# A change to a kernel

A Trainium2 kernel in raw Bass. Each change is traced through the code before it is run; then its result is given, and at the end why.

## The inputs

From the reference program:

~~~python
kernel_name = 'mk_lm_tower_d2_tok_ids512_r4_11baf3'
~~~

The reference program's inputs, by name, type and shape:

~~~text
x: int32 [8, 256]
L0_tok_embed_matrix: float32 [50257, 128]
L0_attn_qkv_w: float32 [384, 128]
L0_attn_qkv_b: float32 [384]
L0_attn_out_w: float32 [128, 128]
L0_attn_out_b: float32 [128]
L0_ffn_Wr: float32 [128, 8]
L0_ffn_br: float32 [8]
L0_ffn_W1: float32 [8, 128, 512]
L0_ffn_b1: float32 [8, 512]
L0_ffn_W2: float32 [8, 512, 128]
L0_ffn_b2: float32 [8, 128]
L1_attn_ln0_w: float32 [128]
L1_attn_ln0_b: float32 [128]
L1_attn_ln1_w: float32 [128, 8]
L1_attn_ln1_b: float32 [128, 8]
L1_attn_qw: float32 [128, 256]
L1_attn_qb: float32 [256]
L1_attn_kw: float32 [128, 256]
L1_attn_kb: float32 [256]
L1_attn_vw: float32 [128, 1024]
L1_attn_vb: float32 [1024]
L1_attn_w1: float32 [1024, 512]
L1_attn_b1: float32 [512]
L1_attn_w2: float32 [512, 128]
L1_attn_b2: float32 [128]
L1_ffn_router_w: float32 [8, 128]
L1_ffn_w_gate: float32 [8, 128, 256]
L1_ffn_w_up: float32 [8, 128, 256]
L1_ffn_w_down: float32 [8, 256, 128]
~~~

## The kernel

This version passes the check below. Parts that the changes do not touch are left out, as marked.

~~~python
from contextlib import ExitStack
import numpy as np
import concourse.bass as bass
from concourse import mybir
F32 = mybir.dt.float32
F32R = mybir.dt.float32r
BF16 = mybir.dt.bfloat16
I32 = mybir.dt.int32
U32 = mybir.dt.uint32
ALU = mybir.AluOpType
ACT = mybir.ActivationFunctionType
AX = mybir.AxisListType.X
P = 128
B, L, D = 8, 256, 128
N = B * L
# ... lines 16 to 20 left out
E, K = 8, 2
F0 = 512
CAP = 640
FT = F0 // P
CT = CAP // P
H1, A1 = 8, 32
G1 = 2
F1 = 512
HE = 256
HT = HE // P
REG = N
TILES2 = N * K // P + E
SPARE = TILES2 * P - 2 * REG
XW = D + 2
EPS = 1e-5
ZW = 2048
NPAIR = TILES2 // 2
CH = 4
BIG = 1.0e6
class Steps:
    def __init__(self, sem, names, ahead=4):
        self.sem, self.names, self.ahead, self.next = sem, list(names), ahead, 0
    def step(self, name):
        assert self.names[self.next] == name, (self.names[self.next], name)
        self.next = (self.next + 1) % len(self.names)
        return self.sem, 1
    def at(self, rnd, name):
        return self.sem, len(self.names) * (rnd + self.ahead) + self.names.index(name) + 1
    def start(self, eng):
        eng.sem_inc(self.sem, len(self.names) * self.ahead)
# ... lines 51 to 62 stand in the diff
                    stage(t - lag, p, (t - lag) // turn)
            else:
                stage(j * turn + (t - lag), p, j + (t - lag) // turn)
    for t in range(first):
        time(t)
    with eng.Fori(0, turns) as j:
        for t in range(first, first + turn):
            time(t, j)
    for t in range(first + turn * turns, rounds + most):
        time(t)
def layouts(i):
    def c(x):
        return np.ascontiguousarray(x)
    return {
        "ids": c(i["x"].reshape(NT, P).T),
        "embed": c(i["L0_tok_embed_matrix"]),
        "wqkv": c(i["L0_attn_qkv_w"].reshape(H0, 3, C0, D).transpose(3, 1, 0, 2).reshape(D, 3 * D)),
        "bqkv": c(i["L0_attn_qkv_b"].reshape(H0, 3, C0).transpose(1, 0, 2).reshape(1, 3 * D)),
        "bv": c(i["L0_attn_qkv_b"].reshape(H0, 3, C0)[:, 2].reshape(D)),
        "wo": c(i["L0_attn_out_w"].T),
        "bo": c(i["L0_attn_out_b"]),
        "wr1": c(i["L0_ffn_Wr"]),
        "br": c(i["L0_ffn_br"]),
        "w1e": c(i["L0_ffn_W1"].transpose(1, 0, 2)),
        "b1e": c(i["L0_ffn_b1"].reshape(E, FT, P).transpose(2, 0, 1)),
        "w2e": c(i["L0_ffn_W2"].reshape(E, FT, P, D).transpose(2, 0, 1, 3)),
        "b2e": c(i["L0_ffn_b2"]),
        "ln0_w": c(i["L1_attn_ln0_w"].reshape(D, 1)),
        "ln0_b": c(i["L1_attn_ln0_b"].reshape(D, 1)),
        "ln1_w": c(i["L1_attn_ln1_w"]),
# ... lines 93 to 107 left out
def lm_tower(nc, a, out):
    with ExitStack() as ctx:
# ... lines 110 to 121 left out
        ps = ctx.enter_context(nc.psum_tensor("ps", [P, 8, 512], F32))
        ident = sb("ident", [P, P])
        before = sb("before", [P, P], BF16)
        ones_bf = sb("ones_bf", [P, P], BF16)
        causal = sb("causal", [P, P])
        zeros = sb("zeros", [P, ZW])
# ... lines 128 to 189 left out
        mask = sb("mask", [P, L])
# ... lines 191 to 258 left out
        q_bd1 = sb1("q_bd1", [P, 2, G1, 4, L])
# ... lines 260 to 285 left out
        pool_const = sem("pool_const")
# ... lines 287 to 295 left out
        PA_POOL = steps("pa_pool", ["rstd eps", "rstd", "residual"])
# ... lines 297 to 300 left out
        PA_PE = steps("pa_pe", ["xT"] + [f"k{g}" for g in range(G0)] + [f"q{g}" for g in range(G0)]
                      + ["v"] + [f"scores{g}" for g in range(G0)])
        PB_DVE = steps("pb_dve", ["rden", "cn"])
        PB_ACT = steps("pb_act", ["mT"] + [f"exp{g}" for g in range(G0)] + ["pv", "cT"])
        PB_PE = steps("pb_pe", ["maxT"] + [f"scores{g}" for g in range(G0)] + ["pv", "ct", "cT", "out"])
        PR_DVE = steps("pr_dve", ["residual", "stats0", "stats1", "mean0", "mean1", "xs0", "xs1", "xsT", "logits",
                                  "top0", "top1", "idx0", "idx1", "idx f", "neg top", "pos", "counts"])
        PR_ACT = steps("pr_act", ["z0", "z1", "top0", "top1"])
        PR_PE = steps("pr_pe", ["xsT", "logits", "pos"])
        PR_POOL = steps("pr_pool", ["rstd eps", "rstd"] + [f"onehot{i}" for i in range(4)]
                        + ["chosen", "over", "pos base", "pos over", "picked0", "picked1", "row ids"])
        PF_DVE = steps("pf_dve", ["pair", "slot", "pair eps", "keep", "slot u", "kept", "kept sum", "kept eps",
                                  "rkept", "gate"])
        PF_POOL = steps("pf_pool", ["sent"])
        ld_xe = [sem("ld_xe0"), sem("ld_xe1")]
        scattered_y1 = [sem("scattered_y1_0"), sem("scattered_y1_1")]
# ... lines 317 to 323 left out
        EX_POOL = steps("ex_pool", ["sent"])
# ... lines 325 to 327 left out
        l1_const = sem("l1_const")
# ... lines 329 to 337 left out
        QB_PE = steps("qb_pe", [f"s{n}" for n in range(6)] + [f"o{n}" for n in range(6)])
        QB_DVE = steps("qb_dve", [f"s{n}" for n in (1, 2, 4, 5)]
                       + [x for n, (_, hs) in enumerate(OUTS) for x in [f"r{n}"] + [f"o{n}{i}" for i in range(len(hs))]]
# ... lines 341 to 346 left out
        QC_ACT = steps("qc_act", [f"f{n}" for n in range(4)])
        QR_PE = steps("qr_pe", ["xsT", "logits", "pos"])
        QR_DVE = steps("qr_dve", ["b2", "h3", "stats0", "stats1", "mean0", "mean1", "xs0", "xs1", "xsT", "logits",
# ... lines 350 to 354 left out
        QF_POOL = steps("qf_pool", ["sent"])
# ... lines 356 to 382 left out
        def zeros_in(buffers):
            return sum(-(-buf.shape[0] * buf.shape[1] // P // ZW) for buf in buffers)
        def zero(sp, buffers, done):
            sent = 0
            for buf in buffers:
                flat = buf.rearrange("(p r) x -> p (r x)", p=P)
                for c in range(0, flat.shape[1], ZW):
                    n = min(ZW, flat.shape[1] - c)
                    sp.dma_start(flat[:, c:c + n], zeros[:, 0:n]).then_inc(done, 16)
                    sent += 16
                    sp.wait_ge(done, sent)
        @block.sync
        def _(sp):
# ... lines 396 to 403 left out
            sp.wait_ge(pool_const, 2)
# ... lines 405 to 408 left out
                sp.dma_start(dst, src).then_inc(ld_we, 16)
                sp.wait_ge(ld_we, 16 * (n + 1))
            for n, (dst, src) in enumerate(W1):
                sp.dma_start(dst, src).then_inc(ld_w1, 16)
                sp.wait_ge(ld_w1, 16 * (n + 1))
            zero(sp, (xe2,), zeroed2)
        N_ZERO1, N_ZERO2 = 16 * zeros_in((xe1, y1)), 16 * zeros_in((xe2,))
        N_W0 = 7 * 16
        @block.gpsimd
        def _(pool):
            for s in (PG_POOL, PA_POOL, PR_POOL, PF_POOL, EX_POOL, QA_POOL, QB_POOL, QR_POOL, QF_POOL):
                s.start(pool)
            pool.memset(ident[:], 0.0).then_inc(pool_const, 1)
            pool.memset(zeros[:], 0.0).then_inc(pool_const, 1)
            pool.wait_ge(pool_const, 2)
            pool.affine_select(out=ident[:], in_=ident[:], compare_op=ALU.not_equal, fill=1.0, base=0,
                               pattern=[[-1, P]], channel_multiplier=1).then_inc(pool_const, 1)
            pool.memset(half_neg[:], -0.5).then_inc(pool_const, 1)
            pool.memset(eps[:], EPS).then_inc(pool_const, 1)
            pool.iota(iota_i[:, 0:E], [[1, E]], base=0, channel_multiplier=0).then_inc(pool_const, 1)
            pool.iota(iota_i[:, 8:16], [[CAP, E]], base=0, channel_multiplier=0).then_inc(pool_const, 1)
            pool.iota(iota_i[:, 16:24], [[REG, E]], base=0, channel_multiplier=0).then_inc(pool_const, 1)
            pool.iota(iota_i[:, 32:64], [[P, NT], [N, K]], base=-K * N,
                      channel_multiplier=1).then_inc(pool_const, 1)
            pool.iota(tiny[:, 0:1], [[0, 1]], base=0, channel_multiplier=1).then_inc(pool_const, 1)
            pool.memset(before[:], 1.0).then_inc(pool_const, 1)
            pool.memset(causal[:], 1.0).then_inc(pool_const, 1)
            pool.wait_ge(pool_const, 12)
            pool.affine_select(out=before[:], in_=before[:], compare_op=ALU.is_gt, fill=0.0, base=0,
# ... lines 438 to 446 stand in the diff
                s.start(dve)
            dve.memset(w_rep[:], 0.0).then_inc(dve_const, 1)
            dve.memset(b_rep[:], 0.0).then_inc(dve_const, 1)
            dve.memset(one[:], 1.0).then_inc(dve_const, 1)
            dve.memset(ones_bf[:], 1.0).then_inc(dve_const, 1)
            dve.memset(v_ext[:], 1.0).then_inc(dve_const, 1)
            dve.memset(counts[:], 0.0).then_inc(dve_const, 1)
            dve.memset(q_bd[:].bitcast(F32), 0.0).then_inc(dve_const, 1)
            dve.wait_ge(pool_const, 10)
            dve.tensor_copy(expert_no[:], iota_i[:, 0:E]).then_inc(dve_const, 1)
            dve.tensor_copy(slot_base1[:, 0], iota_i[:, 8:16]).then_inc(dve_const, 1)
            dve.tensor_copy(slot_base2[:, 0], iota_i[:, 16:24]).then_inc(dve_const, 1)
            dve.tensor_copy(row_id[:].rearrange("p t k -> p (t k)"), iota_i[:, 32:64]).then_inc(dve_const, 1)
            dve.tensor_scalar(tiny[:, 1:2], tiny[:, 0:1], 48, None, ALU.bitwise_and).then_inc(dve_const, 1)
            dve.tensor_scalar(tiny[:, 2:3], tiny[:, 0:1], H0 - 1, None, ALU.bitwise_and).then_inc(dve_const, 1)
            dve.wait_ge(dve_const, 13)
            dve.tensor_scalar(lo_rows[:, 0:1], tiny[:, 1:2], 32.0, None, ALU.is_equal).then_inc(dve_const, 1)
            dve.tensor_scalar(lo_rows[:, 1:2], tiny[:, 1:2], 16.0, None, ALU.is_equal).then_inc(dve_const, 1)
            dve.tensor_copy(head_of[:], tiny[:, 2:3]).then_inc(dve_const, 1)
            dve.wait_ge(dve_const, 16)
            dve.tensor_scalar(head_eq[:], expert_no[:], head_of[:], None, ALU.is_equal).then_inc(dve_const, 1)
            dve.wait_ge(dve_const, 17)
            dve.tensor_copy(head_rows[:], head_eq[0:2 * H0].unsqueeze(2).broadcast_to([2 * H0, H0, P]))\
               .then_inc(dve_const, 1)
            dve.wait_ge(ld_w0, N_W0)
            for x in range(2):
                for dst, src in ((w_rep, wqkv), (b_rep, bqkv)):
                    rows = dst[:, x].rearrange("p g (q r) -> p (g q) r", q=2)
                    for r in range(3):
# ... lines 476 to 484 left out
        def _(pe):
# ... lines 486 to 493 left out
            pe.wait_ge(pool_const, POOL_CONSTS)
        @block.scalar
        def _(act):
# ... lines 497 to 499 left out
        def route(pool, own, dve_steps, b, p, cap, base):
# ... lines 501 to 510 left out
            if cap is not None:
# ... lines 512 to 518 left out
            if cap is not None:
# ... lines 520 to 536 left out
        def scattered(pool, p, u, own, done):
            pool.wait_ge(done[p], 16 * ST * K * (u + 1))
            pool.sem_inc(*own.step("sent"))
# ... lines 540 to 547 left out
        def norm_rows(dve, own, pool_steps, send_steps, b, p, rows):
            dve.wait_ge(*pool_steps.at(b, "rstd"))
            dve.wait_ge(*send_steps.at(b - 2, "sent"))
# ... lines 551 to 554 left out
        def choose(dve, own, b):
            dve.wait_ge(*own.at(b, "logits"))
# ... lines 557 to 581 left out
        def route_logits(pe, own, dve_steps, b, wr):
# ... lines 583 to 586 left out
            mm.then_inc(*own.step("logits"))
# ... lines 588 to 597 left out
        def _(pool):
            def gather(b, p, u):
                pool.wait_ge(*PA_DVE.at(b - 2, "xn1"))
                pool.wait_ge(*PA_POOL.at(b - 2, "residual"))
# ... lines 602 to 609 left out
            def norm_keys(b, p, u):
                pool.wait_ge(*PA_DVE.at(b, "mean1"))
                pool.tensor_tensor(rstd[:], mv[:, :, 1], eps[:], ALU.add).then_inc(*PA_POOL.step("rstd eps"))
                pool.wait_ge(*PA_POOL.at(b, "rstd eps"))
                pool.tensor_tensor(rstd[:], rstd[:], half_neg[:], ALU.pow).then_inc(*PA_POOL.step("rstd"))
            def residual(b, p, u):
                pool.wait_ge(embedded[p], 16 * ST * (u + 1))
                pool.tensor_tensor(h[:, bass.ds(b * ST, ST), :], emb[:, p],
                                   bo_bc[:].unsqueeze(1).broadcast_to([P, ST, D]), ALU.add)\
                    .then_inc(*PA_POOL.step("residual"))
            def norm_route(b, p, u):
# ... lines 621 to 626 left out
            def rows_of(b, p, u):
                route(pool, PR_POOL, PR_DVE, b, p, float(CAP), slot_base1)
            def send(b, p, u):
                pool.wait_ge(zeroed1, N_ZERO1)
                scatter(pool, b, p, PF_DVE, xe1, E * CAP, scattered1)
            def sent(b, p, u):
                scattered(pool, p, u, PF_POOL, scattered1)
            pool.wait_ge(ld_w0, N_W0)
            skewed(pool, [(norm_keys, 1), (norm_route, 3), (residual, 1), (gather, 0), (send, 4), (rows_of, 3),
                          (sent, 4)], B)
        @block.vector
        def _(dve):
# ... lines 639 to 646 left out
            def norm_keys(b, p, u):
                dve.wait_ge(*PA_POOL.at(b, "rstd"))
                for s in range(ST):
                    dve.tensor_scalar(xn[:, p, s], emb[:, p, s], mv[:, s, 0:1], rstd[:, s:s + 1],
                                      ALU.subtract, ALU.mult).then_inc(*PA_DVE.step(f"xn{s}"))
            def turned(b, p, u):
                dve.wait_ge(*PA_PE.at(b, "xT"))
                dve.tensor_copy(xT[:, p], ps[:, 0, 0:L]).then_inc(*PA_DVE.step("xT"))
            def keys(b, p, u):
# ... lines 656 to 669 left out
            def values(b, p, u):
# ... lines 671 to 675 left out
            def maxima(groups):
                def part(b, p, u):
                    for g in groups:
                        dve.wait_ge(*PA_PE.at(b, f"scores{g}"))
# ... lines 680 to 702 left out
            def residual(b, p, u):
                rows = h[:, bass.ds(b * ST, ST), :]
                dve.wait_ge(*PB_PE.at(b, "out"))
                dve.wait_ge(*PA_POOL.at(b, "residual"))
                dve.tensor_tensor(rows, ps[:, 7, L:2 * L].rearrange("p (s d) -> p s d", s=ST), rows, ALU.add)\
                   .then_inc(*PR_DVE.step("residual"))
                dve.wait_ge(*PR_DVE.at(b, "residual"))
                held(dve, held_dve, b)
                row_stats(dve, PR_DVE, b, [h[:, bass.ds(b * ST + s, 1), :] for s in range(ST)])
            def rows_norm(b, p, u):
                norm_rows(dve, PR_DVE, PR_POOL, PF_POOL, b, p, [h[:, bass.ds(b * ST + s, 1), :] for s in range(ST)])
            def rows_turned(b, p, u):
                dve.wait_ge(*PR_PE.at(b, "xsT"))
                dve.tensor_copy(xsT[:], ps[:, 7, 0:L]).then_inc(*PR_DVE.step("xsT"))
            def pick(b, p, u):
                dve.wait_ge(*PR_PE.at(b, "logits"))
                dve.tensor_tensor(lg[:], ps[:, 7, L:L + ST * E].rearrange("p (s e) -> p s e", s=ST),
                                  br_bc[:].unsqueeze(1).broadcast_to([P, ST, E]), ALU.add)\
                   .then_inc(*PR_DVE.step("logits"))
                choose(dve, PR_DVE, b)
            def placed(b, p, u):
                place(dve, PR_DVE, PR_PE, b, 0, 0)
            def finish(b, p, u):
# ... lines 726 to 738 left out
                dve.tensor_reduce(kept_sum[:], kept[:], AX, ALU.add).then_inc(*own.step("kept sum"))
                dve.wait_ge(*own.at(b, "kept sum"))
# ... lines 741 to 747 left out
            skewed(dve, [(stats_keys, 1), (residual, 3), (norm_keys, 1), (rows_norm, 3),
                         (turned, 1), (rows_turned, 3), (finish, 4), (keys, 1), (pick, 3), (queries, 1),
                         (values, 1), (maxima((0,)), 1), (contexts, 2), (maxima((1,)), 1), (placed, 3),
                         (maxima((2, 3)), 1),
                         (less_parts, 1)], B)
        @block.scalar
        def _(act):
            def high(name, x, groups):
                def part(b, p, u):
                    for g in groups:
                        act.wait_ge(*PA_PE.at(b, f"{name}{g | 1}"))
                        act.activation(hi_t[:, (1 - x) * G0 + g],
                                       ps[:, 1 + g // 2, (g % 2) * L:(g % 2 + 1) * L], ACT.Identity,
# ... lines 761 to 763 left out
            def maxima(b, p, u):
                act.wait_ge(*PB_PE.at(b, "maxT"))
                act.activation(mT[:], ps[0:2 * H0, 1, 0:L], ACT.Identity).then_inc(*PB_ACT.step("mT"))
            def exps(groups):
                def part(b, p, u):
                    for g in groups:
                        act.wait_ge(*PB_PE.at(b, f"scores{g}"))
# ... lines 771 to 775 left out
            def sums(b, p, u):
                act.wait_ge(*PB_PE.at(b, "pv"))
                act.activation(pv_sb[:].rearrange("p g t -> p (g t)"), ps[:, 7], ACT.Identity)\
                   .then_inc(*PB_ACT.step("pv"))
            def contexts(b, p, u):
                act.wait_ge(*PB_PE.at(b, "cT"))
                act.activation(cT[:], ps[:, 7, 0:L], ACT.Identity).then_inc(*PB_ACT.step("cT"))
            def weights(b, p, u):
# ... lines 784 to 790 left out
            skewed(act, [(maxima, 2), (exps((0, 1, 2)), 2), (high("k", 1, range(G0)), 1), (exps((3,)), 2), (high("q", 0, range(G0)), 1), (sums, 2), (weights, 3),
                         (contexts, 2)], B)
        @block.tensor
        def _(pe):
            def turn(b, p, u):
# ... lines 796 to 810 left out
            def values(b, p, u):
# ... lines 812 to 815 left out
            def row_scores(groups):
                def part(b, p, u):
                    for g in groups:
# ... lines 819 to 828 left out
                        mm.then_inc(*PA_PE.step(f"scores{g}"))
# ... lines 830 to 835 left out
            def scores(groups):
                def part(b, p, u):
                    for g in groups:
# ... lines 839 to 849 left out
                        mm.then_inc(*PB_PE.step(f"scores{g}"))
                return part
            def weigh(b, p, u):
                pe.wait_ge(*PB_ACT.at(b, "exp3"))
                pe.wait_ge(*PR_DVE.at(b - 1, "logits"))
# ... lines 855 to 874 left out
            def outputs(b, p, u):
# ... lines 876 to 882 left out
            def logits(b, p, u):
                route_logits(pe, PR_PE, PR_DVE, b, wr1)
            def places(b, p, u):
                if not isinstance(b, int) or b + 2 < B:
                    pe.wait_ge(*PA_DVE.at(b + 2, "v"))
                route_places(pe, PR_PE, PR_POOL, b, 0)
            skewed(pe, [(turn_max, 2), (scores((0, 1)), 2), (turn, 1), (scores((2,)), 2), (rows_turn, 3),
                        (project("k", 1, range(G0)), 1), (scores((3,)), 2), (logits, 3), (project("q", 0, range(G0)), 1), (values, 1),
                        (weigh, 2), (row_scores((0, 1)), 1), (turn_sums, 2), (row_scores((2,)), 1), (places, 3),
                        (turn_contexts, 2), (row_scores((3,)), 1), (outputs, 2)], B)
        N_SENT1 = 16 * ST * K * B // 2
        HALF = CAP // 2
        @block.sync
        def _(sp):
# ... lines 897 to 902 left out
            skewed(sp, [(load, 0)], E)
        @block.tensor
        def _(pe):
            pe.wait_ge(ld_w1, N_W1)
            pe.wait_ge(*PR_DVE.at(B - 1, "logits"))
# ... lines 908 to 912 left out
            pe.wait_ge(*PR_DVE.at(B - 1, "counts"))
            def turn(e, p, u):
# ... lines 915 to 941 left out
            skewed(pe, [(up, 1), (turn, 0), (down, 1)], E)
        @block.scalar
        def _(act):
# ... lines 945 to 952 left out
            skewed(act, [(up, 1)], E)
        @block.vector
        def _(dve):
            dve.wait_ge(ld_w1, N_W1)
            dve.wait_ge(b1_ready, 1)
            dve.tensor_tensor(b1_all[:], ps[:, 7, 0:4], b1[:], ALU.add).then_inc(l1_const, 1)
            dve.wait_ge(ld_we, N_WE)
            def turn(e, p, u):
# ... lines 961 to 966 left out
                dve.tensor_copy(xeT[:, p, 4 * P:], ps[:, 1, 0:P]).then_inc(*EX_TD.step("xT tail"))
            def down(e, p, u):
                b2 = b2e[:, bass.ds(e, 1)]
                dve.wait_ge(*EX_DD.at(e - 1, "dst"))
                dve.wait_ge(*EX_D.at(e, "down"))
                dve.tensor_tensor(yb[:, 0:4], ps[:, 6].rearrange("p (j d) -> p j d", j=4),
                                  b2.broadcast_to([P, 4, D]), ALU.add)\
                   .then_inc(*EX_DD.step("b2"))
                dve.wait_ge(*EX_D.at(e, "down tail"))
                dve.tensor_tensor(yb[:, 4:5], ps[:, 7:8, 0:D], b2, ALU.add)\
                   .then_inc(*EX_DD.step("b2 tail"))
                dve.wait_ge(*EX_DD.at(e, "b2 tail"))
                dve.wait_ge(*EX_POOL.at(e - 2, "sent"))
                dve.tensor_tensor(ye[:, p], yb[:], xe[:, p, :, D + 1:D + 2].broadcast_to([P, CT, D]),
                                  ALU.mult).then_inc(*EX_DD.step("weighted"))
                dve.tensor_scalar(dst_u[:, p], xe[:, p, :, D], float(K * N), None, ALU.add)\
                   .then_inc(*EX_DD.step("dst"))
            skewed(dve, [(turn, 0), (down, 1)], E)
        @block.gpsimd
        def _(pool):
            def send(e, p, u):
                pool.wait_ge(*EX_DD.at(e, "dst"))
                held(pool, held_pool, e)
                for j in range(CT):
                    pool.indirect_dma_start(
                        out=y1, out_offset=bass.IndirectOffsetOnAxis(ap=dst_u[:, p, j:j + 1], axis=0),
                        in_=ye[:, p, j], in_offset=None, bounds_check=K * N - 1, oob_is_err=False,
                    ).then_inc(scattered_y1[p], 16)
                pool.wait_ge(scattered_y1[p], 16 * CT * (u + 1))
# ... lines 996 to 1001 stand in the diff
                sp.wait_ge(scattered_y1[q], N_SENT_Y1)
            def load(b, p, u):
                sp.wait_ge(*QA_DVE.at(b - 2, "h2"))
                for k in range(K):
                    sp.dma_start(yy[:, p, k], y1.rearrange("(k t p) d -> k p t d", k=K, t=NT)
                                 [k][:, bass.ds(b * ST, ST), :]).then_inc(ld_yy[p], 16)
            skewed(sp, [(load, 0)], B)
        @block.gpsimd
        def _(pool):
            def norm_outputs(b, p, u):
                pool.wait_ge(*QB_DVE.at(b, "mean1"))
                pool.tensor_tensor(rstd_o[:], mv_o[:, :, 1], eps[:], ALU.add)\
                    .then_inc(*QB_POOL.step("rstd eps"))
                pool.wait_ge(*QB_POOL.at(b, "rstd eps"))
                pool.tensor_tensor(rstd_o[:], rstd_o[:], half_neg[:], ALU.pow).then_inc(*QB_POOL.step("rstd"))
            def norm_keys(name):
                def norm(b, p, u):
                    pool.wait_ge(*QA_DVE.at(b, name + "mean1"))
                    pool.tensor_tensor(rstd_a[:], mv_a[:, :, 1], eps[:], ALU.add)\
                        .then_inc(*QA_POOL.step(name + "rstd eps"))
                    pool.wait_ge(*QA_POOL.at(b, name + "rstd eps"))
                    pool.tensor_tensor(rstd_a[:], rstd_a[:], half_neg[:], ALU.pow)\
                        .then_inc(*QA_POOL.step(name + "rstd"))
                return norm
            def residual(b, p, u):
                rows = h[:, bass.ds(b * ST, ST), :]
                pool.wait_ge(*QA_DVE.at(b, "x1_1"))
                pool.tensor_tensor(rows, rows, x1[:, p], ALU.add).then_inc(*QA_POOL.step("h x1"))
            def norm_route(b, p, u):
                pool.wait_ge(*QR_DVE.at(b, "mean1"))
                pool.tensor_tensor(rstd_b[:], mv_b[:, :, 1], eps[:], ALU.add)\
                    .then_inc(*QR_POOL.step("rstd eps"))
                pool.wait_ge(*QR_POOL.at(b, "rstd eps"))
                pool.tensor_tensor(rstd_b[:], rstd_b[:], half_neg[:], ALU.pow)\
                    .then_inc(*QR_POOL.step("rstd"))
            def rows_of(b, p, u):
                route(pool, QR_POOL, QR_DVE, b, p, None, slot_base2)
            def send(b, p, u):
# ... lines 1040 to 1049 stand in the diff
                    pool.wait_ge(*QB_ACT.at(b, f"s{n}"))
# ... lines 1051 to 1061 stand in the diff
                dve.tensor_tensor(yy[:, p, 0], yy[:, p, 0], yy[:, p, 1], ALU.add).then_inc(*QA_DVE.step("add"))
                dve.wait_ge(*QA_DVE.at(b, "add"))
                dve.tensor_tensor(rows, yy[:, p, 0], rows, ALU.add).then_inc(*QA_DVE.step("h2"))
                dve.wait_ge(*QA_DVE.at(b, "h2"))
                held(dve, held_dve, b)
                for s in range(ST):
                    dve.bn_stats(stats_a[:, s], h[:, bass.ds(b * ST + s, 1), :].rearrange("p a d -> p (a d)"))\
                       .then_inc(*QA_DVE.step(f"stats{s}"))
                dve.wait_ge(*QA_DVE.at(b, "stats1"))
                held(dve, held_dve, b)
                for s in range(ST):
                    dve.bn_aggr(mv_a[:, s], stats_a[:, s]).then_inc(*QA_DVE.step(f"mean{s}"))
            def norm1(b, p, u):
                dve.wait_ge(*QA_POOL.at(b, "rstd"))
                for s in range(ST):
                    dve.tensor_scalar(x1[:, p, s:s + 1], h[:, bass.ds(b * ST + s, 1), :], mv_a[:, s, 0:1],
                                      rstd_a[:, s:s + 1], ALU.subtract, ALU.mult)\
                       .then_inc(*QA_DVE.step(f"x1_{s}"))
                dve.wait_ge(*QA_DVE.at(b, "x1_1"))
                for s in range(ST):
                    dve.bn_stats(stats_a[:, s], x1[:, p, s]).then_inc(*QA_DVE.step(f"n stats{s}"))
                dve.wait_ge(*QA_DVE.at(b, "n stats1"))
                held(dve, held_dve, b)
                for s in range(ST):
                    dve.bn_aggr(mv_a[:, s], stats_a[:, s]).then_inc(*QA_DVE.step(f"n mean{s}"))
            def norm2(b, p, u):
                dve.wait_ge(*QA_POOL.at(b, "n rstd"))
                for s in range(ST):
                    dve.tensor_scalar(n0[:, s], x1[:, p, s], mv_a[:, s, 0:1], rstd_a[:, s:s + 1],
                                      ALU.subtract, ALU.mult).then_inc(*QA_DVE.step(f"n0_{s}"))
            def turned(b, p, u):
                dve.wait_ge(*QA_PE.at(b, "xT"))
                dve.tensor_copy(x1T[:, p], ps[:, 0, 0:L]).then_inc(*QA_DVE.step("x1T"))
# ... lines 1095 to 1100 stand in the diff
                    dve.tensor_scalar(k_T1[:, p, g], exp_k[:, g], hi, lo, ALU.min, ALU.max)\
                       .then_inc(*QA_DVE.step(f"k{g}"))
                for g in range(G1):
                    dve.wait_ge(*QA_ACT.at(b, f"q{g}"))
                    for q in range(4):
                        r = slice(32 * q, 32 * q + 32)
                        dve.tensor_scalar(q_bd1[r, p, g, q], exp_q[r, g], hi, lo, ALU.min, ALU.max)\
                           .then_inc(*QA_DVE.step(f"q{g}{q}"))
            def outputs(b, p, u):
                dve.wait_ge(*QB_DVE.at(b - 1, "n1"))
                for n in (1, 2, 4, 5):
                    g, m = n // 3, n % 3
                    dve.wait_ge(*QB_PE.at(b, f"s{n}"))
                    bank = ps[:, 3 + n % 4]
                    if m < 2:
                        hs = slice(4 * g + 2 * m, 4 * g + 2 * m + 2)
                        dve.tensor_tensor(s_T0[:, hs], bank.rearrange("p (h l) -> p h l", h=2),
                                          mask[:].unsqueeze(1).broadcast_to([P, 2, L]), ALU.mult)\
                           .then_inc(*QB_DVE.step(f"s{n}"))
                    else:
                        dve.tensor_tensor(s_T1[:, 4 * g:4 * g + 4], bank.rearrange("p (h l) -> p h l", h=4),
                                          causal[:].unsqueeze(1).broadcast_to([P, 4, P]), ALU.mult)\
                           .then_inc(*QB_DVE.step(f"s{n}"))
                for n, (s, hs) in enumerate(OUTS):
                    dve.wait_ge(*QB_PE.at(b, f"o{n}"))
                    bank = ps[:, 3 + (n + 2) % 4, 0:(D + 1) * len(hs)].rearrange("p (h d) -> p h d", d=D + 1)
                    dve.reciprocal(r_den[:, n, 0:len(hs)].unsqueeze(2), bank[:, :, D:D + 1])\
                       .then_inc(*QB_DVE.step(f"r{n}"))
                    dve.wait_ge(*QB_DVE.at(b, f"r{n}"))
# ... lines 1130 to 1133 left out
            def output_stats(b, p, u):
# ... lines 1135 to 1144 left out
            def norm_outputs(b, p, u):
# ... lines 1146 to 1151 left out
            def features(heads):
                def part(b, p, u):
                    for n in heads:
                        dve.wait_ge(*QC_PE.at(b, f"y{n // 2}"))
                        dve.scalar_tensor_tensor(yT[:, n], ps[:, 1 + n // 2 % 2, (n % 2) * L:(n % 2 + 1) * L],
                                                 ln1[:, 0, n:n + 1], x1T[:, p], ALU.mult, ALU.add)\
                           .then_inc(*QC_DVE.step(f"y{n}"))
                return part
            def residual(b, p, u):
# ... lines 1161 to 1164 left out
                   .then_inc(*QR_DVE.step("b2"))
                dve.wait_ge(*QA_POOL.at(b, "h x1"))
                dve.wait_ge(*QR_DVE.at(b, "b2"))
                dve.scalar_tensor_tensor(rows, att[:], 0.0, rows, ALU.max, ALU.add)\
                   .then_inc(*QR_DVE.step("h3"))
                dve.wait_ge(*QR_DVE.at(b, "h3"))
                held(dve, held_dve, b)
                row_stats(dve, QR_DVE, b, [h[:, bass.ds(b * ST + s, 1), :] for s in range(ST)])
            def rows_norm(b, p, u):
                norm_rows(dve, QR_DVE, QR_POOL, QF_POOL, b, p, [h[:, bass.ds(b * ST + s, 1), :] for s in range(ST)])
            def rows_turned(b, p, u):
                dve.wait_ge(*QR_PE.at(b, "xsT"))
                dve.tensor_copy(xsT[:], ps[:, 7, 0:L]).then_inc(*QR_DVE.step("xsT"))
            def pick(b, p, u):
                dve.wait_ge(*QR_PE.at(b, "logits"))
                dve.tensor_copy(lg[:].rearrange("p s e -> p (s e)"), ps[:, 7, L:L + ST * E])\
                   .then_inc(*QR_DVE.step("logits"))
                choose(dve, QR_DVE, b)
            def placed(b, p, u):
                place(dve, QR_DVE, QR_PE, b, 1, 7)
            def finish(b, p, u):
                own = QF_DVE
                dve.wait_ge(*QR_ACT.at(b, "top1"))
                dve.tensor_reduce(psum_k[:], e_top[:], AX, ALU.add).then_inc(*own.step("pair"))
                dve.wait_ge(*own.at(b, "pair"))
                dve.reciprocal(rk[:], psum_k[:]).then_inc(*own.step("rk"))
                dve.wait_ge(*QR_POOL.at(b, "row ids"))
                dve.tensor_reduce(slot[:], picked[:], AX, ALU.add).then_inc(*own.step("slot"))
                dve.wait_ge(*own.at(b, "slot"))
# ... lines 1194 to 1206 stand in the diff
                    act.wait_ge(*QA_PE.at(b, name))
                    for g in range(G1):
                        act.activation(dst[:, g], ps[:, bank, g * L:(g + 1) * L], ACT.Exp,
                                       bias=qkb[:, x, g:g + 1]).then_inc(*QA_ACT.step(f"{name}{g}"))
            def values(b, p, u):
                for n in range(4):
                    s, half = n // 2, n % 2
                    act.wait_ge(*QA_PE.at(b, f"v{n}"))
                    act.activation(v1[:, p, s, 4 * half:4 * half + 4, 0:D],
                                   ps[:, 2 - n % 2].rearrange("p (h d) -> p h d", h=4), ACT.Identity)\
                       .then_inc(*QA_ACT.step(f"v{n}"))
            def scores(b, p, u):
                for n, hs in ((0, slice(0, 2)), (3, slice(4, 6))):
                    act.wait_ge(*QB_PE.at(b, f"s{n}"))
                    act.activation(s_T0[:, hs].rearrange("p h l -> p (h l)"), ps[:, 3 + n], ACT.Identity)\
                       .then_inc(*QB_ACT.step(f"s{n}"))
            def features(b, p, u):
                act.wait_ge(*QC_PE.at(b, "f"))
                for n in range(4):
                    act.activation(h1T[:, n], ps[:, 3 + n, 0:L], ACT.Relu, bias=b1_all[:, n:n + 1])\
                       .then_inc(*QC_ACT.step(f"f{n}"))
            def weights(b, p, u):
                act.wait_ge(*QR_DVE.at(b, "neg top"))
# ... lines 1230 to 1239 stand in the diff
                pe.wait_ge(*QR_DVE.at(b - 3, "b2"))
                for s in range(ST):
                    pe.transpose(ps[:, 0, s * P:(s + 1) * P], x1[:, p, s], ident[:])
                for s in range(ST):
                    mm = pe.transpose(ps[:, 0, L + s * P:L + (s + 1) * P], n0[:, s], ident[:])
                mm.then_inc(*QA_PE.step("xT"))
            def keys(b, p, u):
                pe.wait_ge(*QA_DVE.at(b, "x0T"))
                pe.wait_ge(*QA_ACT.at(b - 1, "v3"))
                for x, name, bank in ((1, "k", 2), (0, "q", 1)):
                    for g in range(G1):
                        mm = pe.matmul(ps[:, bank, g * L:(g + 1) * L], qkw[:, x, g], x0T[:], start=True,
                                       stop=True)
                    mm.then_inc(*QA_PE.step(name))
            def values(b, p, u):
                for n in range(4):
                    s, half = n // 2, n % 2
                    pe.wait_ge(*QA_ACT.at(b, ("k1", "q1", "v0", "v1")[n]))
                    pe.matmul(ps[:, 2 - n % 2], x1T[:, p, s * P:(s + 1) * P],
                              vw[:, 4 * half:4 * half + 4].rearrange("p h d -> p (h d)"), start=True,
                              stop=True).then_inc(*QA_PE.step(f"v{n}"))
            def outputs(b, p, u):
                pe.wait_ge(*QA_DVE.at(b, "q13"))
                pe.wait_ge(*QC_ACT.at(b - 2, "f3"))
                for n in range(6):
                    g, m = n // 3, n % 3
                    if n >= 4:
                        pe.wait_ge(*(QB_ACT.at(b, "s0") if n == 4 else QB_DVE.at(b, "s1")))
                    if m < 2:
                        rhs, key = q_bd1[:, p, g, 2 * m:2 * m + 2], k_T1[:, p, g, 0:P]
                    else:
                        rhs, key = q_bd1[:, p, g, :, P:L], k_T1[:, p, g, P:L]
# ... lines 1272 to 1291 left out
                        for i in range(2):
                            for s in range(ST):
                                mm = pe.transpose(ps[:, 1 + n % 2, i * L + s * P:i * L + (s + 1) * P],
                                                  on[:, s, 2 * n + i], ident[:])
                        mm.then_inc(*QC_PE.step(f"y{n}"))
                return part
            def features(heads):
                def part(b, p, u):
                    pe.wait_ge(*QC_DVE.at(b, f"y{heads[-1]}"))
                    for hd in heads:
                        for n in range(4):
                            mm = pe.matmul(ps[:, 3 + n, 0:L], w1[:, hd, n * P:(n + 1) * P], yT[:, hd],
                                           start=(hd == 0), stop=(hd == H1 - 1))
                    if heads[-1] == H1 - 1:
                        mm.then_inc(*QC_PE.step("f"))
                return part
            def project(b, p, u):
                pe.wait_ge(*QR_DVE.at(b - 1, "b2"))
                pe.wait_ge(*QC_ACT.at(b, "f3"))
                for s in range(ST):
                    for f in range(F1 // P):
                        mm = pe.matmul(ps[:, 0, s * P:(s + 1) * P], h1T[:, f, s * P:(s + 1) * P], w2[:, f],
                                       start=(f == 0), stop=(f == F1 // P - 1))
                mm.then_inc(*QO_PE.step("out"))
            def rows_turn(b, p, u):
                route_turn(pe, QR_PE, QR_DVE, b, p)
            def logits(b, p, u):
                route_logits(pe, QR_PE, QR_DVE, b, wr2)
            def places(b, p, u):
                route_places(pe, QR_PE, QR_POOL, b, 7)
# ... lines 1322 to 1328 stand in the diff
        def _(pool):
            def send(t, p, u):
                pool.wait_ge(*FD_DVE.at(t, "dst"))
                held(pool, held_pool, t)
                for i in range(2):
                    pool.indirect_dma_start(
                        out=y2, out_offset=bass.IndirectOffsetOnAxis(ap=dst2_u[:, p, i, 0:1], axis=0),
                        in_=yo[:, p, i], in_offset=None, bounds_check=K * N - 1, oob_is_err=False,
                    ).then_inc(scattered_y2[p], 16)
            skewed(pool, [(send, 2)], NPAIR)
        @block.vector
        def _(dve):
            n = [1]
            def then(ins):
                n[0] += 1
                ins.then_inc(table, 1)
                dve.wait_ge(table, n[0])
            dve.wait_ge(*QF_DVE.at(B - 1, "gate"))
            dve.wait_ge(table, 1)
            then(dve.tensor_copy(t_no[:, :, 0], t_no_i[:]))
            then(dve.tensor_scalar(n_tiles[:, 0], counts[0:1, 1], float(P - 1), None, ALU.add))
            then(dve.tensor_copy(n_i[:], n_tiles[:, 0]))
            then(dve.tensor_scalar(n_i[:], n_i[:], 7, None, ALU.arith_shift_right))
            then(dve.tensor_copy(n_tiles[:, 0], n_i[:]))
            then(dve.memset(t_start[:], 0.0))
            then(dve.tensor_tensor_scan(ends[:, 0], n_tiles[:, 0], t_start[:, 0:E], 0.0, ALU.add, ALU.add))
            then(dve.tensor_tensor(t_past[:], t_no[:].broadcast_to([1, TILES2, E - 1]),
                                   ends[:, :, 0:E - 1].broadcast_to([1, TILES2, E - 1]), ALU.is_ge))
            then(dve.tensor_reduce(t_e[:], t_past[:], AX, ALU.add))
            then(dve.tensor_tensor(t_past[:], t_past[:], n_tiles[:, :, 0:E - 1].broadcast_to([1, TILES2, E - 1]),
# ... lines 1359 to 1373 left out
            def turn(t, p, u):
# ... lines 1375 to 1378 left out
            def down(t, p, u):
                if not isinstance(u, int) or u > 0:
# ... lines 1381 to 1388 left out
            skewed(dve, [(hidden(0), 1), (turn, 0), (hidden(1), 1), (down, 2)], NPAIR, peeled=2)
        @block.sync
        def _(sp):
# ... lines 1392 to 1400 left out
            skewed(sp, [(load, 0)], NPAIR)
        @block.scalar
        def _(act):
# ... lines 1404 to 1408 left out
            def turn(t, p, u):
                for i in range(2):
                    act.wait_ge(*FH_PE.at(t, f"guT{i}"))
                    act.activation(guT[:, i].rearrange("p c t -> p (c t)"), ps[:, 5 + i, 0:HE], ACT.Identity)\
                       .then_inc(*FH_ACT.step(f"guT{i}"))
            skewed(act, [(hidden, 1), (turn, 1)], NPAIR)
        @block.tensor
        def _(pe):
            pe.wait_ge(table, N_TABLE + 1)
            pe.wait_ge(*QF_DVE.at(B - 1, "gate"))
            experts = {}
            def look(t, p, u):
                regs = [pe.alloc_register(f"expert{t if isinstance(t, int) else "loop%d" % p}_{i}") for i in range(4)]
# ... lines 1422 to 1424 left out
            def look_last(t, p, u):
                if isinstance(t, int) and t == NPAIR - 1:
# ... lines 1427 to 1433 left out
            def turn(t, p, u):
# ... lines 1435 to 1453 left out
            skewed(pe, [(look, 1), (up, 1), (turn, 0), (look_last, 2), (down, 2), (turn_hidden, 1)], NPAIR)
        @block.sync
        def _(sp):
# ... lines 1457 to 1468 left out
        def _(dve):
# ... lines 1470 to 1475 left out
def kernel(**inputs):
# ... lines 1477 to 1485 left out
    return r.results[0]["out"].reshape(B, L, D)
~~~

## The check

Each version is built for the chip and then run in the instruction-level simulator with its race detector on. The run must end, and the outputs must be finite and agree with the reference within bounds. A version can fail by a data race, a semaphore race, a deadlock, NaN or inf, wrong values, a read of memory that it has not written, or a refusal by the build. The simulator fills memory that was never written with NaN and refuses most reads of bytes that still belong to an earlier tile. The race detector takes semaphore waits and drains, with what follows from them, as order. Queue order serves between TensorE's matmuls and transposes, except in the row-tile case below; on another engine it does not order a compute instruction's write after an earlier compute instruction's read, whatever the distance. It also counts as data races, when nothing orders them, two engines on one PSUM bank and 32-partition quadrant, reads included; two matmuls from different row tiles of one tiling mode into one bank and quadrant; and two Pool instructions in which different Q7 cores both read or both write the same 16 partitions, the cores being counted from each operand's start partition. A wait on an engine's compute instruction covers its earlier compute instructions. Most reads of SBUF or PSUM bytes last written under another tensor's name are refused, padding included.

## Change 1, to the kernel above

~~~diff
--- before.py
+++ after.py
@@ -51,12 +51,13 @@
 def held(eng, sem, rnd):
     if not isinstance(rnd, int):
         eng.sem_inc(sem, 1)
-def skewed(eng, stages, rounds, turn=2, peeled=0):
+def skewed(eng, stages, rounds, turn=2, peeled=0, opening=None):
+    assert opening is None or len(opening) == sum(lag < 2 for _, lag in stages)
     most = max(lag for _, lag in stages)
     first = -(-most // turn) * turn + peeled
     turns = (rounds - first) // turn
     def time(t, j=None):
-        for stage, lag in stages:
+        for stage, lag in (opening if opening and t < 2 else stages):
             p = (t - lag) % turn
             if j is None:
                 if 0 <= t - lag < rounds:
@@ -438,9 +439,12 @@
                                pattern=[[1, P]], channel_multiplier=-1).then_inc(pool_const, 1)
             pool.affine_select(out=causal[:], in_=causal[:], compare_op=ALU.is_ge, fill=0.0, base=0,
                                pattern=[[1, P]], channel_multiplier=-1).then_inc(pool_const, 1)
+            pool.memset(mask[:, P:], 1.0).then_inc(pool_const, 1)
+            pool.wait_ge(pool_const, 14)
+            pool.tensor_copy(mask[:, 0:P], causal[:]).then_inc(pool_const, 1)
             pool.iota(t_no_i[:], [[1, TILES2]], base=0, channel_multiplier=0).then_inc(table, 1)
             pool.wait_ge(ld_ids, 16)
-        POOL_CONSTS = 14
+        POOL_CONSTS = 16
         @block.vector
         def _(dve):
             for s in (PA_DVE, PB_DVE, PR_DVE, PF_DVE, EX_W, EX_TD, EX_DD, QA_DVE, QB_DVE, QC_DVE, QR_DVE, QF_DVE, FT_DVE, FU_DVE, FD_DVE):
@@ -996,6 +1000,7 @@
                 pool.sem_inc(*EX_POOL.step("sent"))
             skewed(pool, [(send, 1)], E)
         N_SENT_Y1 = 16 * CT * E // 2
+        L1_CONSTS = 4
         @block.sync
         def _(sp):
             for q in range(2):
@@ -1040,10 +1045,7 @@
                 scatter(pool, b, p, QF_DVE, xe2, E * REG, scattered2)
             def sent(b, p, u):
                 scattered(pool, p, u, QF_POOL, scattered2)
-            pool.memset(q_bd1[:], 0.0).then_inc(l1_const, 1)
             pool.memset(v1[:, :, :, :, D:], 1.0).then_inc(l1_const, 1)
-            pool.memset(mask[:, P:], 1.0).then_inc(l1_const, 1)
-            pool.tensor_copy(mask[:, 0:P], causal[:]).then_inc(l1_const, 1)
             pool.wait_ge(zeroed2, N_ZERO2)
             def masks(b, p, u):
                 for n, hs in ((0, slice(0, 2)), (3, slice(4, 6))):
@@ -1051,11 +1053,12 @@
                     pool.tensor_tensor(s_T0[:, hs, 0:P], s_T0[:, hs, 0:P],
                                        causal[:].unsqueeze(1).broadcast_to([P, 2, P]), ALU.mult)\
                         .then_inc(*QB_POOL.step(f"mask{n}"))
-            skewed(pool, [(masks, 1), (norm_outputs, 1), (norm_keys(""), 0), (residual, 0), (norm_keys("n "), 0),
-                          (norm_route, 3), (send, 4), (rows_of, 3), (sent, 4)], B)
+            first_norm, second_norm = norm_keys(""), norm_keys("n ")
+            skewed(pool, [(masks, 1), (norm_outputs, 1), (first_norm, 0), (residual, 0), (second_norm, 0),
+                          (norm_route, 3), (send, 4), (rows_of, 3), (sent, 4)], B,
+                    opening=[(first_norm, 0), (residual, 0), (second_norm, 0), (masks, 1), (norm_outputs, 1)])
         @block.vector
         def _(dve):
-            dve.wait_ge(l1_const, 5)
             def stream(b, p, u):
                 rows = h[:, bass.ds(b * ST, ST), :]
                 dve.wait_ge(ld_yy[p], 16 * K * (u + 1))
@@ -1095,6 +1098,8 @@
                 dve.tensor_scalar(x0T[:], ps[:, 0, L:], ln0[:, 0:1], ln0[:, 1:2], ALU.mult, ALU.add)\
                    .then_inc(*QA_DVE.step("x0T"))
             def clip(b, p, u):
+                if isinstance(b, int) and b == 0:
+                    dve.wait_ge(l1_const, L1_CONSTS)
                 lo, hi = float(np.exp(np.float32(-10))), float(np.exp(np.float32(10)))
                 for g in range(G1):
                     dve.wait_ge(*QA_ACT.at(b, f"k{g}"))
@@ -1194,13 +1199,20 @@
                 dve.tensor_copy(slot_u[:, p], slot[:]).then_inc(*own.step("slot u"))
                 dve.tensor_tensor(xs[:, p, :, :, D + 1], e_top[:], rk[:].unsqueeze(2).broadcast_to([P, ST, K]),
                                   ALU.mult).then_inc(*own.step("gate"))
-            skewed(dve, [(finish, 4), (outputs, 1), (features(range(4)), 2), (output_stats, 1),
-                         (features((4, 5)), 2), (stream, 0), (features((6, 7)), 2), (norm_outputs, 1), (norm1, 0), (residual, 3), (norm2, 0), (rows_norm, 3), (turned, 0),
-                         (rows_turned, 3), (clip, 0), (pick, 3), (placed, 3)], B)
+            features03, features45, features67 = features(range(4)), features((4, 5)), features((6, 7))
+            skewed(dve, [(finish, 4), (outputs, 1), (features03, 2), (output_stats, 1), (features45, 2), (stream, 0),
+                         (features67, 2), (norm_outputs, 1), (norm1, 0), (residual, 3), (norm2, 0),
+                         (rows_norm, 3), (turned, 0), (rows_turned, 3), (clip, 0), (pick, 3), (placed, 3)], B,
+                   opening=[(stream, 0), (norm1, 0), (norm2, 0), (turned, 0), (clip, 0), (outputs, 1),
+                            (output_stats, 1), (norm_outputs, 1)])
         @block.scalar
         def _(act):
             act.activation(exp_first[:], one[:], ACT.Exp)
-            act.wait_ge(l1_const, 5)
+            act.wait_ge(scattered_y1[0], N_SENT_Y1)
+            act.wait_ge(scattered_y1[1], N_SENT_Y1)
+            for p in range(2):
+                act.activation(q_bd1[:, p].rearrange("p g q l -> p (g q l)"), zeros[:], ACT.Identity)\
+                   .then_inc(l1_const, 1)
             def exps(b, p, u):
                 act.wait_ge(*QA_DVE.at(b - 1, "q13"))
                 for x, dst, name, bank in ((1, exp_k, "k", 2), (0, exp_q, "q", 1)):
@@ -1230,10 +1242,11 @@
                 for s in range(ST):
                     act.activation(e_top[:, s], top8[:, s, 0:K], ACT.Exp, bias=neg_top[:, s:s + 1])\
                        .then_inc(*QR_ACT.step(f"top{s}"))
-            skewed(act, [(scores, 1), (features, 2), (exps, 0), (values, 0), (weights, 3)], B)
+            skewed(act, [(scores, 1), (features, 2), (exps, 0), (values, 0), (weights, 3)], B,
+                   opening=[(exps, 0), (values, 0), (scores, 1)])
         @block.tensor
         def _(pe):
-            pe.wait_ge(l1_const, 5)
+            pe.wait_ge(l1_const, L1_CONSTS)
             pe.wait_ge(*EX_DD.at(E - 1, "b2 tail"))
             def turn(b, p, u):
                 pe.wait_ge(*QA_DVE.at(b, "n0_1"))
@@ -1322,7 +1335,8 @@
             skewed(pe, [(outputs, 1), (turn_outputs((0, 1)), 2), (project, 3), (features((0, 1)), 2),
                         (turn_outputs((2,)), 2), (features((2, 3)), 2), (turn_outputs((3,)), 2),
                         (features((4, 5, 6)), 2), (turn, 0), (rows_turn, 3), (features((7,)), 2), (keys, 0),
-                        (logits, 3), (values, 0), (places, 3)], B)
+                        (logits, 3), (values, 0), (places, 3)], B,
+                   opening=[(turn, 0), (keys, 0), (values, 0), (outputs, 1)])
         N_SENT2 = 16 * ST * K * B // 2
         N_TABLE = 17
         @block.gpsimd
~~~

### Trace

1. Hunks in order.
- `skewed` gains `opening`, a stage list used for t < 2, with a length assert.
- The Pool prologue fills `mask` and counts on `pool_const`; POOL_CONSTS goes from 14 to 16.
- `L1_CONSTS = 4` is introduced.
- The Pool layer-1 block loses the fills of `q_bd1` and `mask` and gains an opening of 5 stages.
- DVE loses `wait_ge(l1_const, 5)`, gets a wait in `clip` at b == 0, and gains an opening of 8 stages.
- ACT waits for `scattered_y1` and writes `q_bd1` from `zeros`, with an opening of 3.
- PE waits for L1_CONSTS and has an opening of 4. Its `outputs` stage uses PSUM banks 3 to 6.

2. The assert and the loop bounds. Stages with lag below 2 number 5 on Pool (`masks`, `norm_outputs`, three of lag 0), 8 on DVE (five of lag 0, three of lag 1), 3 on ACT and 4 on PE. All equal the lengths of the openings. With `most` at 3 or 4, `first` is 4, so t = 0 and 1 are always peeled and integer. Stages of lag 2 and more would not run there anyway, so none is lost.

3. Does `Steps.step` refuse the new order? Each object has its own cycle. QA_DVE sees stream, norm1, norm2, turned, clip. QB_DVE sees outputs, output_stats, norm_outputs. QA_POOL and QB_POOL keep their inner orders, as do QA_ACT, QB_ACT, QA_PE and QB_PE. Only the interleaving between objects changes, so the asserts hold.

4. `pool_const`. Increments: ident and zeros 2, select 3, half_neg 4, eps 5, four iotas 9, tiny 10, before 11, causal 12, two selects 14, `mask[:, P:]` 15, copy 16. The wait for 14 before the copy covers the select on `causal`; the later memset gives 15 on the same engine and comes after it. Is `mask` visible to DVE in layer 1? PE has `pe.wait_ge(pool_const, POOL_CONSTS)`, now 16, and DVE reads `mask` only after `QB_PE.at(b, f"s{n}")`. That chain orders it.

5. `l1_const`. Increments left: `b1_all` 1, `v1` ones 1, two ACT activations 2, which makes 4. PE waits for 4 at the head of its layer-1 attention block, and DVE waits for 4 before its first write to `q_bd1`. All four producers run before anything that depends on those waits, so no cycle is formed.

6. The ACT fill of `q_bd1`. `q_bd1[:, p]` has 2·4·256 = 2048 elements per partition, equal to ZW, so shapes agree; an SBUF to SBUF Identity is legal on ScalarE. `zeros` was written by Pool before its wait for 2, and the y1 scatters that ACT waits for were issued after that. The other uses of `zeros` by SP are reads. N_SENT_Y1 is 16·5·8/2 = 320, and each parity receives four experts at 80. Those scatters follow `dst` of the last expert, so the expert work on buffers that `q_bd1` may overlay has ended. The allocator lines are left out.

7. The wait removed from the head of DVE's block. Its first access is in `stream`, after `ld_yy`, which SP loads only after both `scattered_y1` counts. The first reads of ACT's stages, in `exps`, follow QA_PE steps, and PE has waited for `l1_const`. These orders stand.

8. Deadlock at t = 1? DVE runs stream(1), norm1(1), norm2(1), turned(1), clip(1), then outputs(0). PE runs turn(1), keys(1), values(1), outputs(0). keys(1) wants `v3` of round 0, which ACT gives at t = 0. exps(1) wants `q13` of round 0, given at t = 0. clip(1) wants ACT's k and q of round 1, given before scores(0). Nobody waits for outputs(0) before reaching it, so this runs. Bank 0 in turn(1) is safe too: `n0_1` of round 1 follows DVE's turned(0).

9. Banks 3 to 6 between outputs(0) and outputs(1). Question: what holds PE's outputs(1) until DVE has read the results of outputs(0)? DVE reads `bank = ps[:, 3 + (n + 2) % 4, ...]` for n = 0 to 5, that is banks 5, 6, 3, 4, 5, 6. The last reads of round 0 are o2 on bank 3, o3 on bank 4, o4 on bank 5 and o5 on bank 6. Scores of round 1 go to `ps[:, 3 + n % 4]`: s0 to bank 3, s1 to 4, s2 to 5, s3 to 6, as DVE's and ACT's reads of those banks show.

10. The waits at the head of PE's `outputs` with b = 1 are `QA_DVE.at(b, "q13")` and `QC_ACT.at(b - 2, "f3")`. The second is for round -1: with `ahead=4` its value is below what `start` added, so it passes at once. The first is given by clip(1). Under the old DVE list at t = 1, outputs(0) stood ahead of clip(0 lag, b = 1), so `q13` of round 1 covered every read of outputs(0). Under the opening, clip(1) comes ahead of outputs(0), and `q13` of round 1 says nothing about those reads.

11. Can another wait on PE supply it? PE's t = 1 ends with outputs(0), and the t = 2 list begins with outputs(1), so no stage lies between. The waits inside the score loop begin at `if n >= 4`; s0 to s3 have none. `QB_DVE.at(b, "s1")` of round 1 would cover the old reads, since DVE reaches s1(1) after outputs(0), but it precedes only s5. Lines 1272 to 1291 are left out. Reuse of banks 5 and 6 inside outputs(0) can show that o0 and o1 were read, but reading o2 to o5 has no later writer inside that round. No printed line covers them.

12. Do later rounds have the hole? At t = 2 DVE uses the normal list, outputs(1) before clip(2), so outputs(2) gets its order from `q13` of round 2, and `f3` of round 0 is also real. The hole is only at the passage from t = 1 to t = 2.

13. What happens there. PE may write s0 of round 1 to bank 3 while DVE is waiting for or reading o2 of round 0, on the same partitions. The Trainium skill's PSUM page says that a TensorE write and a VectorE read on one bank and quadrant must be kept apart by semaphores, with nothing arbitrating in the hardware. PE needs nothing from DVE to go on, and DVE still has reciprocals and scalings to do for six groups. The accesses are unordered on every schedule.

14. Weighing. Counts, shapes, step asserts and the deadlock check all close. The fault left is the lost order between DVE's o2 to o5 reads of round 0 and PE's s0 to s3 writes of round 1. Overwritten values would follow from it, but the race detector should meet the unordered pair first. A hidden wait in lines 1272 to 1291 is the only thing that could save it. The forecast is a data race on PSUM banks 3 to 6.

Verdict before the run: it fails with a data race (chance of passing: 10 in 100).

### Result

The version failed with a data race.

~~~text
PsumBankConflict: PSUM bank conflict (core 0): PE WRITE(ps) and the earlier DVE READ(ps) both use PSUM bank 3, partitions 0-31, and nothing orders them: the earlier instruction is DVE instruction #605 and engine PE is only synchronized with DVE instructions through #602.
Prior Instruction I-4163 : DVE TensorScalarPtr out=[dt.float32@o_set+896:[[2048, 128], [1, 128]]] in=[dt.float32@ps_set+1665:[[4096, 128], [1, 128]], dt.float32@r_den_set+7:[[18, 128], [1, 1]], dt.float32@vb_bc_set+896:[[1024, 128], [1, 128]]] op0=AluOpType.mult reverse0=False op1=AluOpType.add reverse1=False apply_transpose=False is_tensor_scalar_addr=False is_scalar_tensor_tensor=True is_tensor_tensor_scan=False negate_second_output=False  update:S[qb_dve]++1
Current Instruction I-5668 :  PE Matmult wait:S[qc_act]>=16 out=[dt.float32@ps_set+1536:[[4096, 128], [1, 512]]] in=[dt.float32@q_bd1_set+2048:[[4096, 128], [1, 512]], dt.float32@k_T1_set+512:[[1024, 128], [1, 128]]] start_tensor_calc=True stop_tensor_calc=True tile_size=(128, 128) tile_position=(0, 0)  update:S[qb_pe]++1
~~~

## Trying a fix

Steps 10 to 13 found this. The earlier DVE #605 reads bank 3 for round 0's `o2` (`r_den` offset 7); PE's `s0` of round 1 waits only for `qc_act` 16, the past-due `f3`, and covers DVE through #602. PE must also await round 0's last `o5` read.

~~~diff
--- before.py
+++ after.py
@@ -1275,4 +1275,6 @@
                 pe.wait_ge(*QA_DVE.at(b, "q13"))
                 pe.wait_ge(*QC_ACT.at(b - 2, "f3"))
+                if isinstance(b, int) and b == 1:
+                    pe.wait_ge(*QB_DVE.at(b - 1, f"o{len(OUTS) - 1}{len(OUTS[-1][1]) - 1}"))
                 for n in range(6):
                     g, m = n // 3, n % 3
~~~

The last `o` step of round 0 covers DVE's earlier bank reads, so `s0` to `s3` of round 1 follow them all. DVE reaches that step from work PE has already issued at t = 1, so no cycle arises. From round 2 on, `q13` still covers the reads, and the loop is unchanged. The remaining risk is another order lost through the openings in left-out lines; the printed buffers and banks show none. Chance of passing: 88 in 100.

The patched version passed the check.

The run confirms that awaiting the last `o5` read of round 0 at b = 1 closes the fault; the patched version was not run on a chip. The patch cures it and keeps every hunk, giving up the overlap of `s0` to `s2` of round 1 with reads of other banks.

The cause's "waits only for `qc_act` 16" is false: `pe.wait_ge(*QA_DVE.at(b, "q13"))` stands there too. No other place needs mending in the printed lines.

## Why change 1 failed

The rule is the PSUM page's: two engines on one bank and quadrant need an order. Before the change `(outputs, 1)` stood before `(clip, 0)` in DVE's list at t = 1, so `q13` supplied it. The opening puts `(clip, 0)` first, so DVE gives `q13` of round 1 before its `o` reads of round 0.

A chip could give wrong values: that page says colliding reads return wrong data and raise `PSUM_COLLISION`, and late reads could find round 1's scores (not run).

The trace in hindsight. Steps 9 to 11 decided it; the message names the very pair they predicted, o2 against s0 on bank 3.

Step 10 is false in "its value is below what `start` added": 4·(−1+4)+3+1 = 16 equals the 4·4 = 16 added. The wait still passes at once.

Step 13 is false in "for six groups". With #602 likely the end of o1, only o2 to o5, four groups, can be open, as step 11 itself implies.

Step 11 rested on left-out lines; the result settles that no wait there covers the o2 read. Step 6 left the overlay of `q_bd1` open; the patched version keeps that fill, so the check accepts it. Step 6 is also too wide in "Those scatters follow `dst` of the last expert": each expert's scatters wait for its own `dst`, and only the last expert's follow that one. The full counts include those, so its conclusion stands.

To carry over. When stages of one engine's software pipeline are reordered, even for the first rounds only, check for each buffer or PSUM bank that another engine reuses whether some wait ahead of the reuse still counts an increment that follows the last access of the earlier round.
